# A change to a kernel

A Trainium2 kernel in raw Bass. Each change is traced through the code before it is run; then its result is given, and at the end why.

## The inputs

From the reference program:

~~~python
kernel_name = 'mk_hybrid_d1_jaxref_r8_d144c7'
~~~

The reference program's inputs, by name, type and shape:

~~~text
L0_attn_a_x: float32 [4, 1024, 128]
L0_attn_a_ln1_w: float32 [128]
L0_attn_a_ln1_b: float32 [128]
L0_attn_a_ln2_w: float32 [128]
L0_attn_a_ln2_b: float32 [128]
L0_attn_a_time_decay: float32 [128]
L0_attn_a_time_first: float32 [128]
L0_attn_a_tmk: float32 [128]
L0_attn_a_tmv: float32 [128]
L0_attn_a_tmr: float32 [128]
L0_attn_a_att_kw: float32 [128, 128]
L0_attn_a_att_vw: float32 [128, 128]
L0_attn_a_att_rw: float32 [128, 128]
L0_attn_a_att_ow: float32 [128, 128]
L0_attn_a_f_tmk: float32 [128]
L0_attn_a_f_tmr: float32 [128]
L0_attn_a_f_kw: float32 [512, 128]
L0_attn_a_f_rw: float32 [128, 128]
L0_attn_a_f_vw: float32 [128, 512]
L0_attn_b_Wq: float32 [128, 128]
L0_attn_b_bq: float32 [128]
L0_attn_b_Wk: float32 [128, 128]
L0_attn_b_bk: float32 [128]
L0_attn_b_Wv: float32 [128, 128]
L0_attn_b_bv: float32 [128]
L0_attn_b_Wo: float32 [128, 128]
L0_attn_b_bo: float32 [128]
L0_attn_b_gamma: float32 [128]
L0_attn_b_beta: float32 [128]
L0_attn_b_rel_bias: float32 [16, 32, 32]
L0_ffn_gate: float32 [128, 8]
L0_ffn_W1: float32 [8, 128, 256]
L0_ffn_b1: float32 [8, 256]
L0_ffn_W2: float32 [8, 256, 128]
L0_ffn_b2: float32 [8, 128]
~~~

## The kernel

This version passes the check below. Parts that the changes do not touch are left out, as marked.

~~~python
from contextlib import ExitStack
import numpy as np
import concourse.bass as bass
from concourse import mybir
F32 = mybir.dt.float32
BF16 = mybir.dt.bfloat16
F32R = mybir.dt.float32r
ALU = mybir.AluOpType
ACT = mybir.ActivationFunctionType
AX = mybir.AxisListType
P = 128
B, T, C = 4, 1024, 128
N = B * T
CH = 512
# ... lines 15 to 18 left out
NH, D = 16, 8
HG = 4
S = 32
SW = 17
EPS = 1e-5
NEG = -1.0e30
QK_ROWS = 6 * D
REL0 = QK_ROWS
MAX0 = REL0 + 3 * SW
ROWS = MAX0 + 3
VW = D + 1
VG = 8 * HG * VW
SCALE = D ** -0.5
GRID_SCALE = ((S - 1) / (T - 1)) ** 2
# ... lines 33 to 47 left out
class Steps:
    def __init__(self, sem, names):
        self.sem, self.names = sem, names
    def start(self, eng):
        eng.sem_inc(self.sem, len(self.names))
    def at(self, name, it):
        return it * len(self.names) + (self.names.index(name) + 1)
    def wait(self, eng, name, it):
        eng.wait_ge(self.sem, self.at(name, it))
def build(nc, x, w, out):
    with ExitStack() as ctx:
        def sb(name, shape, dt=F32):
            return ctx.enter_context(nc.sbuf_tensor(name, shape, dt))
        def sem(name):
            return ctx.enter_context(nc.semaphore(name))
        bank = [ctx.enter_context(nc.psum_tensor(f"bank{i}", [P, CH], F32)) for i in range(3)]
        psum_pair = [ctx.enter_context(nc.psum_tensor(f"pair{i}", [P, 2, CH], F32)) for i in range(2)]
        bank += [psum_pair[0][:, 0, :], psum_pair[0][:, 1, :], psum_pair[1][:, 0, :], psum_pair[1][:, 1, :]]
        bank.append(ctx.enter_context(nc.psum_tensor("bank7", [P, CH], F32)))
        bank = [b if i in (3, 4, 5, 6) else b[:, :] for i, b in enumerate(bank)]
        X = sb("X", [P, N])
        H = sb("H", [P, B * (T + 1) + CH + 1])
# ... lines 70 to 73 left out
        pick = sb("pick", [P, S], BF16)
# ... lines 75 to 93 left out
        XP = sb("XP", [P, N])
# ... lines 95 to 105 left out
        def cut(*dims, dt=F32):
            n = int(np.prod(dims))
            words = n if dt == F32 else (n + 1) // 2
            a = arena[:, used[0]:used[0] + words]
            used[0] += words
            assert used[0] <= ARENA, used
            if dt != F32:
                a = a.bitcast(dt)
            if len(dims) == 1:
                return a
            names = "abcd"[:len(dims)]
            return a.rearrange(f"p ({' '.join(names)}) -> p {' '.join(names)}",
                               **{k: v for k, v in zip(names[1:], dims[1:])})
# ... lines 119 to 122 left out
        def col(t, a, n=CH):
            return t[:, bass.ds(a, n)]
# ... lines 125 to 132 left out
        def apart(e):
            e.sem_inc(waits_met[e.engine], 1)
# ... lines 135 to 152 left out
        def layer_norm(tag, src, keep_first, double, affine, shifted, pe_first, dve_first):
# ... lines 154 to 194 left out
            def dve(e):
# ... lines 196 to 200 left out
                def step(ins):
                    n[0] += 1
                    ins.then_inc(dchain, 1)
                    e.wait_ge(dchain, n[0])
                e.wait_ge(summed, NCH)
                ve, sd, r1, t1, r2, r12 = (v[:, :] for v in var)
                step(e.tensor_scalar(ve, PV, EPS, None, ALU.add))
                e.wait_ge(rooted, 1)
                step(e.reciprocal(r1, sd))
                if double:
                    step(e.tensor_tensor(t1, PV, r1, ALU.mult))
                    step(e.tensor_tensor(t1, t1, r1, ALU.mult))
# ... lines 213 to 215 left out
                    step(e.tensor_tensor(r12, r1, r2, ALU.mult))
                parts = [r12] if double else [r1]
                if keep_first:
                    parts.append(r1)
                for s, r in enumerate(parts):
                    a, q = rp[:, s, :], lr[:, s, :]
                    step(e.tensor_copy(a, r))
                    step(e.tensor_tensor(q, r, a, ALU.subtract))
                    step(e.tensor_copy(a[32:64], q[32:64]))
                    step(e.tensor_copy(a[64:96], q[64:96]))
                    step(e.tensor_tensor(q[64:96], q[64:96], a[64:96], ALU.subtract))
                    last = e.tensor_copy(a[64:96], q[64:96])
                    if s == len(parts) - 1:
                        last.then_inc(scaled, 1)
                for c in range(NCH):
# ... lines 231 to 237 left out
                    ins = e.tensor_tensor(hc, xc, bank[3 + 2 * (c % 2)], ALU.mult)
                    ins.then_inc(normed, 1)
                    if keep_first:
                        e.tensor_tensor(XP[:, c * CH:(c + 1) * CH], xc, bank[4 + 2 * (c % 2)],
                                        ALU.mult).then_inc(normed, 1)
            def act(e):
# ... lines 244 to 253 left out
                if affine:
                    for c in range(NCH):
                        e.wait_ge(normed, scales * c + 1)
                        e.activation(H[:, hcol(c):hcol(c) + CH], TMP[c % 2], ACT.Identity,
                                     scale=vec(affine[0]), bias=vec(affine[1])).then_inc(done, 1)
# ... lines 259 to 264 left out
        def time_mix():
            wts = cut(3, P)
            wo = cut(P)
            wm = cut(3, 2, P)
            mix1 = cut(3)
            negw = cut(1)
            PP, AA, BB = cut(T + 1), cut(T + 1), cut(T + 1)
            EA, EX = [cut(4, CH), cut(4, CH)], [cut(4, CH), cut(4, CH)]
            EV, NV, SR = [[cut(CH), cut(CH)] for _ in range(3)]
            G1, G3, PM = [[cut(CH), cut(CH)] for _ in range(3)]
# ... lines 275 to 279 left out
            dve = Steps(sem("tm_dve"), [
# ... lines 281 to 283 left out
            act = Steps(sem("tm_act"), ["sg0", "sg1", "ex0", "ex1"])
            pool = Steps(sem("tm_pool"), ["c0", "c1", "g0", "h0", "den0", "g1", "h1", "den1"])
# ... lines 286 to 288 left out
            def f_pool(e):
                pool.start(e)
                with e.Fori(1, B + 1) as it:
                    for c in range(2):
                        dve.wait(e, f"m{c}", it)
                        act.wait(e, f"ex{c}", it - 1)
                        e.tensor_tensor(EA[c][:, 2, :], PP[:, c * CH:(c + 1) * CH], PM[c],
                                        ALU.subtract).then_inc(pool.sem, 1)
                    for c in range(2):
                        act.wait(e, f"ex{c}", it)
                        dve.wait(e, f"bb{c}", it)
                        e.tensor_tensor(G1[c], EX[c][:, 2, :], AA[:, c * CH:(c + 1) * CH],
                                        ALU.mult).then_inc(pool.sem, 1)
                        e.tensor_tensor(G3[c], EX[c][:, 2, :], BB[:, c * CH:(c + 1) * CH],
                                        ALU.mult).then_inc(pool.sem, 1)
                        pool.wait(e, f"h{c}", it)
                        e.tensor_tensor(G3[c], G3[c], EX[c][:, 3, :], ALU.add).then_inc(pool.sem, 1)
            def f_act(e):
# ... lines 307 to 309 left out
                with e.Fori(1, B + 1) as it:
# ... lines 311 to 320 left out
            def f_pe(e):
                e.wait_ge(ready, 3)
                def kvr_of(c, first):
                    for m in range(3):
                        for half in range(2):
                            last = e.matmul(bank[3 * c + m], wm[:, m, half, :], col(H, first - half),
                                            start=(half == 0), stop=(half == 1))
                    last.then_inc(kvr, 1)
                kvr_of(0, 1)
                with e.Fori(1, B + 1) as it:
                    at = it * (T + 1) - (T + 1)
                    dve.wait(e, "nv1", it - 1)
                    act.wait(e, "sg1", it - 1)
                    kvr_of(1, at + 1 + CH)
# ... lines 335 to 337 left out
                    kvr_of(0, at + 1 + T + 1)
                    dve.wait(e, "rw1", it)
                    e.matmul(bank[7], wo, PM[1], start=True, stop=True).then_inc(owd, 1)
            def f_dve(e):
# ... lines 342 to 346 left out
                e.tensor_scalar(mix1, vecs[:, TMK:TMR + 1], -1.0, 1.0, ALU.mult, ALU.add).then_inc(ready, 1)
                e.wait_ge(ready, 2)
                for m in range(3):
                    e.tensor_scalar(wm[:, m, 0, :], wts[:, m, :], vecs[:, TMK + m:TMK + m + 1], None, ALU.mult)
                    last = e.tensor_scalar(wm[:, m, 1, :], wts[:, m, :], mix1[:, m:m + 1], None, ALU.mult)
                last.then_inc(ready, 1)
                e.tensor_scalar(negw, negw, -1.0, None, ALU.mult).then_inc(ready, 1)
# ... lines 354 to 356 left out
                def inc(ins):
                    ins.then_inc(dve.sem, 1)
                with e.Fori(1, B + 1) as it:
# ... lines 360 to 362 left out
                    lo = [slice(c * CH, (c + 1) * CH) for c in range(2)]
                    hi = [slice(c * CH + 1, (c + 1) * CH + 1) for c in range(2)]
# ... lines 365 to 370 left out
                    for c in range(2):
                        w_(f"pp{c}")
                        inc(e.scalar_tensor_tensor(out=EA[c][:, 0, :], in0=PP[:, lo[c]], scalar=negw,
                                                   in1=PP[:, hi[c]], op0=ALU.add, op1=ALU.subtract))
                        inc(e.tensor_tensor(EA[c][:, 1, :], bank[3 * c], PP[:, hi[c]], ALU.subtract))
                        inc(e.scalar_tensor_tensor(out=PM[c], in0=bank[3 * c], scalar=u, in1=PP[:, lo[c]],
                                                   op0=ALU.add, op1=ALU.max))
                    for c in range(2):
                        w_(f"m{c}")
                        inc(e.scalar_tensor_tensor(out=EA[c][:, 3, :], in0=bank[3 * c], scalar=u, in1=PM[c],
                                                   op0=ALU.add, op1=ALU.subtract))
                    for c in range(2):
                        act.wait(e, f"ex{c}", it)
                        inc(e.tensor_tensor(EV[c], EX[c][:, 1, :], bank[3 * c + 1], ALU.mult))
                    for c in range(2):
                        w_("ev1" if c == 0 else "aa0")
                        inc(e.tensor_tensor_scan(AA[:, hi[c]], EX[c][:, 0, :], EV[c],
                                                 AA[:, c * CH:c * CH + 1], ALU.mult, ALU.add))
                        if c:
                            w_("bb0")
                        inc(e.tensor_tensor_scan(BB[:, hi[c]], EX[c][:, 0, :], EX[c][:, 1, :],
                                                 BB[:, c * CH:c * CH + 1], ALU.mult, ALU.add))
                        inc(e.tensor_tensor(NV[c], EX[c][:, 3, :], bank[3 * c + 1], ALU.mult))
# ... lines 394 to 399 left out
                    def ns(c):
                        w_(f"num{c}")
                        inc(e.tensor_tensor(NUM[c], NUM[c], SR[c], ALU.mult))
                    def rw(c):
                        w_(f"ns{c}")
                        inc(e.tensor_tensor(RW[c], NUM[c], DN[c], ALU.mult))
# ... lines 406 to 413 left out
                    for c in range(2):
                        e.wait_ge(owd, it * 2 + (c - 1))
                        xp = col(XP, xcol + c * CH)
# ... lines 417 to 420 left out
        def channel_mix(wait_h):
            wk, wr, wv = cut(FB * P), cut(P), cut(FB, P)
            mix1 = cut(2)
            TK, TR, XK, XR = [[cut(CH), cut(CH)] for _ in range(4)]
            R = [cut(FB, CH), cut(FB, CH)]
            Q = [cut(FB, CH), cut(FB, CH)]
            SR = [cut(CH), cut(CH)]
            KV = [cut(CH), cut(CH)]
            XS = [cut(CH), cut(CH)]
# ... lines 430 to 433 left out
            dve = Steps(sem("cm_dve"), ["tk0", "tr0", "xk0", "xr0", "tk1", "tr1", "xk1", "xr1",
                                        "sq0", "sq1", "kv0", "xa0", "kv1", "xa1"])
            act = Steps(sem("cm_act"), ["ra0", "rb0", "sg0", "ra1", "rb1", "sg1"])
            pool = Steps(sem("cm_pool"), ["xs0", "xs1", "sq0", "sq1"])
            def f_sp(e):
                tm_dve.wait(e, "x1", B)
                for dst, src in ((wk, w["f_kw"]), (wr, w["f_rw"]), (wv, w["f_vw"])):
                    e.dma_start(dst, src).then_inc(load, 16)
            def f_pe(e):
                e.wait_ge(load, 48)
                with e.Fori(1, B + 1) as it:
# ... lines 445 to 463 left out
            def f_act(e):
                act.start(e)
                with e.Fori(1, B + 1) as it:
# ... lines 467 to 476 left out
            def f_pool(e):
                tm_dve.wait(e, "x1", B)
                pool.start(e)
                with e.Fori(1, B + 1) as it:
                    for c in range(2):
                        at = it * T + (c * CH - T)
                        dve.wait(e, f"xa{c}", it - 1)
                        e.tensor_tensor(XS[c], col(X, at), col(XP, at), ALU.add).then_inc(pool.sem, 1)
                    for c in range(2):
                        act.wait(e, f"rb{c}", it)
                        e.tensor_tensor(Q[c][:, 2:4, :], R[c][:, 2:4, :], R[c][:, 2:4, :],
                                        ALU.mult).then_inc(pool.sem, 1)
            def f_dve(e):
                wait_h(e, NCH)
                e.tensor_scalar(mix1, vecs[:, FTMK:FTMR + 1], -1.0, 1.0, ALU.mult, ALU.add).then_inc(ready, 1)
                e.wait_ge(ready, 1)
                dve.start(e)
                def inc(ins):
                    ins.then_inc(dve.sem, 1)
                with e.Fori(1, B + 1) as it:
                    for c in range(2):
                        at = it * (T + 1) + (c * CH - T)
                        e.wait_ge(hidden, it * 6 + (3 * c - 6))
                        inc(e.tensor_scalar(TK[c], col(H, at - 1), mix1[:, 0:1], None, ALU.mult))
                        inc(e.tensor_scalar(TR[c], col(H, at - 1), mix1[:, 1:2], None, ALU.mult))
                        dve.wait(e, f"tk{c}", it)
                        inc(e.scalar_tensor_tensor(out=XK[c], in0=col(H, at), scalar=vec(FTMK), in1=TK[c],
                                                   op0=ALU.mult, op1=ALU.add))
                        dve.wait(e, f"tr{c}", it)
                        inc(e.scalar_tensor_tensor(out=XR[c], in0=col(H, at), scalar=vec(FTMR), in1=TR[c],
                                                   op0=ALU.mult, op1=ALU.add))
                    for c in range(2):
                        act.wait(e, f"ra{c}", it)
                        inc(e.tensor_tensor(Q[c][:, 0:2, :], R[c][:, 0:2, :], R[c][:, 0:2, :], ALU.mult))
                    for c in range(2):
                        at = it * T + (c * CH - T)
                        e.wait_ge(out_d, it * 2 + (c - 1))
                        act.wait(e, f"sg{c}", it)
                        inc(e.tensor_tensor(KV[c], bank[(2, 7)[c]], SR[c], ALU.mult))
                        dve.wait(e, f"kv{c}", it)
                        pool.wait(e, f"xs{c}", it)
                        inc(e.tensor_tensor(col(X, at), KV[c], XS[c], ALU.add))
# ... lines 519 to 521 left out
        def experts(tag, before, wait_h, last_stage):
            used[0] = OPERANDS
            w1, w2 = cut(E, HB * P), cut(E, HB, P)
            gw = cut(E)
            GT = cut(N + CH, dt=BF16)
            HGT = [cut(HB, CH), cut(HB, CH)]
            r0 = used[0]
            R = [cut(HB, CH), cut(HB, CH)]
            G3 = arena[:, r0:r0 + NBLK * P // 2].bitcast(BF16).rearrange("p (b n) -> p b n", b=NBLK)
            LP, PA, KA, O1, O2 = (cut(NBLK, E) for _ in range(5))
            m1, m2, m3 = cut(NBLK), cut(NBLK), cut(NBLK)
# ... lines 533 to 552 left out
            def f_sp(e):
# ... lines 554 to 556 left out
                if last_stage:
                    stored = sem("stored")
                    with e.Fori(1, NCH + 1) as it:
                        e.wait_ge(added, it + AHEAD)
                        e.dma_start(out[:, bass.ds(it * CH - CH, CH)], col(X, it * CH - CH)).then_inc(stored, 16)
                    e.wait_ge(stored, 16 * NCH)
            def f_pool(e):
# ... lines 564 to 568 left out
                for k, (x_, hi, lo) in enumerate(((w1, w1_hi, w1_lo), (w2, w2_hi, w2_lo))):
                    e.wait_ge(w_hi, k + 1)
                    e.tensor_tensor(lo[:], x_, hi[:].bitcast(F32), ALU.subtract).then_inc(w_split, 1)
                e.wait_ge(logit, 1)
                for c in range(NCH):
                    r = slice(c * CH, (c + 1) * CH)
                    e.wait_ge(hi_in, c + 1)
                    e.tensor_tensor(h_lo[:, r], H[:, r], h_hi[:, r].bitcast(F32), ALU.subtract).then_inc(in_split, 1)
# ... lines 577 to 579 left out
            def f_pe(e):
# ... lines 581 to 592 left out
                def z(s, at, ex):
                    e.matmul(bank[1 + s], pick_e[:, ex:ex + 1].to_broadcast([P, P]), col(GT, at),
                             start=True, stop=True)
                    for k in range(HB):
                        ks = slice(k * P, (k + 1) * P)
                        e.matmul(psum_pair[s][:, k, :], w1_hi[:, ex, ks], col(h_hi, at), start=True, stop=False)
                        e.matmul(psum_pair[s][:, k, :], w1_hi[:, ex, ks], col(h_lo, at), start=False, stop=False)
                        m = e.matmul(psum_pair[s][:, k, :], w1_lo[:, ex, ks], col(h_hi, at), start=False, stop=True)
# ... lines 601 to 610 left out
                with e.Fori(1, NCH // 2 + 1) as it:
                    for cc in range(2):
                        yb = bank[(0, 7)[cc]]
                        at = it * 2 * CH + (cc - 2) * CH
                        for ex in range(E):
# ... lines 616 to 618 left out
                            if ex + LEAD < E:
                                z((ex + LEAD) % 2, at, ex + LEAD)
                            else:
                                z((ex + LEAD) % 2, at + CH, ex + LEAD - E)
                            if ex == 0:
                                e.wait_ge(added, it * 2 + (cc - 2) + AHEAD - 1)
                                for k in range(3):
                                    e.matmul(yb, b2p[:, k, :], col(GT, at), start=(k == 0), stop=False)
# ... lines 627 to 635 left out
            def f_act(e):
                e.wait_ge(load, n_load)
                e.activation(w1_hi[:], w1, ACT.Copy).then_inc(w_hi, 1)
                e.activation(w2_hi[:], w2, ACT.Copy).then_inc(w_hi, 1)
                for c in range(NCH):
                    wait_h(e, c + 1)
                    r = slice(c * CH, (c + 1) * CH)
                    e.activation(h_hi[:, r], H[:, r], ACT.Copy).then_inc(hi_in, 1)
# ... lines 644 to 647 left out
                def relu(s, ex):
                    e.wait_ge(z_done, s + 1)
                    e.wait_ge(gated, s - 1 + AHEAD)
                    for k in range(HB):
                        ins = e.activation(R[ex % 2][:, k, :], psum_pair[ex % 2][:, k, :], ACT.Relu,
                                           bias=b1[:, ex * HB + k:ex * HB + k + 1])
                    ins.then_inc(relu_d, 1)
                relu(0, 0)
                with e.Fori(1, NCH // 2 + 1) as it:
                    for cc in range(2):
                        for ex in range(E):
# ... lines 659 to 662 left out
                            e.activation(HG_HI[:, ex % 4], HGT[ex % 2], ACT.Copy).then_inc(hi_done, 1)
            N_GATE = 2 + 16 + 5
            def f_dve(e):
                n = [0]
                def step(ins, dep=True):
                    n[0] += 1
                    ins.then_inc(chain, 1)
# ... lines 670 to 672 left out
                if tag == "f1":
# ... lines 674 to 676 left out
                    def st(ins):
                        cnt[0] += 1
                        ins.then_inc(b2c, 1)
                        e.wait_ge(b2c, cnt[0])
                    st(e.tensor_copy(b2p[:, :, :], b2rep[:, :, :]))
                    st(e.tensor_tensor(b2t[:, :, :], b2rep[:, 1:3, :], b2p[:, 1:3, :], ALU.subtract))
                    st(e.tensor_copy(b2p[:, 1:3, :], b2t[:, :, :]))
                    st(e.tensor_tensor(b2t[:, 1, :], b2t[:, 1, :], b2p[:, 2, :], ALU.subtract))
                    st(e.tensor_copy(b2p[:, 2, :], b2t[:, 1, :]))
# ... lines 686 to 690 left out
                step(e.tensor_tensor(LP, lg, over(m1), ALU.subtract))
# ... lines 692 to 694 left out
                step(e.tensor_tensor(KA, KA, tie_b, ALU.mult))
                step(e.tensor_reduce(m2, KA, AX.X, ALU.max))
                step(e.tensor_tensor(O1, KA, over(m2), ALU.is_equal))
                step(e.scalar_tensor_tensor(out=LP, in0=O1, scalar=-2.0, in1=PA, op0=ALU.mult, op1=ALU.add))
                step(e.tensor_reduce(m1, LP, AX.X, ALU.max))
                step(e.tensor_tensor(KA, LP, over(m1), ALU.is_ge))
                step(e.tensor_tensor(KA, KA, tie_b, ALU.mult))
# ... lines 702 to 704 left out
                step(e.tensor_tensor(PA, PA, O1, ALU.mult))
                step(e.tensor_reduce(m3, PA, AX.X, ALU.add))
                step(e.reciprocal(m1, m3))
                step(e.tensor_tensor(PA, PA, over(m1), ALU.mult))
                e.wait_ge(zero, 1)
                step(e.tensor_copy(G3[:, :, 0:E], PA))
                step(e.tensor_tensor(KA, PA, G3[:, :, 0:E], ALU.subtract))
                step(e.tensor_copy(G3[:, :, E:2 * E], KA))
                step(e.tensor_tensor(LP, KA, G3[:, :, E:2 * E], ALU.subtract))
# ... lines 714 to 721 left out
                def gate(s, ex):
# ... lines 723 to 725 left out
                    e.tensor_tensor(HGT[ex % 2], R[ex % 2],
                                    bank[1 + ex % 2].unsqueeze(1).to_broadcast([P, HB, CH]),
                                    ALU.mult).then_inc(gated, 1)
# ... lines 729 to 732 left out
                def body(it, first):
                    for cc in range(2):
                        for ex in range(E):
# ... lines 736 to 739 left out
                            e.tensor_tensor(HG_LO[:, ex % 4], HGT[ex % 2], HG_HI[:, ex % 4].bitcast(F32),
                                            ALU.subtract).then_inc(lo_done, 1)
# ... lines 742 to 745 left out
                with e.Fori(2, NCH // 2 + 1) as it:
# ... lines 747 to 755 left out
        scr_q = nc.dram_tensor("scratch_q_parts", (B, 3, 2, P, CH), BF16, kind="Internal").ap()
        scr_k = nc.dram_tensor("scratch_k_parts", (B, 3, P, T), BF16, kind="Internal").ap()
        scr_v = nc.dram_tensor("scratch_values", (B, HG, P, VG), F32, kind="Internal").ap()
        scr_rel = nc.dram_tensor("scratch_bias_parts", (HG, 3, HG, S, T), BF16, kind="Internal").ap()
        scr_max = nc.dram_tensor("scratch_max_parts", (HG, 3, HG * 8, P), BF16, kind="Internal").ap()
        def attention(before, wait_h):
            QL = cut(HG, 2, HG, CH, dt=BF16)
            QU = cut(HG, HG, CH, dt=BF16)
            KK = cut(HG, HG, T, dt=BF16)
            VS = cut(HG, VG + 32)
            wqkv, wo = cut(3, P), cut(P)
            grid, rel = cut(T), cut(NH * S)
            bqs = cut(1)
            VA = cut(HG, 8, HG * VW)
            dump = [cut(CH, dt=BF16), cut(CH, dt=BF16)]
            NM = [cut(2, HG, 4), cut(2, HG, 4)]
            PF = [cut(HG, 4), cut(HG, 4)]
            NF, NR = cut(P), cut(P)
            N3 = [cut(3, P, dt=BF16), cut(3, P, dt=BF16)]
# ... lines 775 to 782 stand in the diff
            ATT = H[:, 0:T].rearrange("p (k c) -> p k c", k=8)
            ATTT = H[:, T:2 * T]
            OS = [H[:, 2 * T + i * CH:2 * T + (i + 1) * CH] for i in range(2)]
            load = sem("at_weights")
            const_rows = sem("at_key_rows")
# ... lines 788 to 800 stand in the diff
            ring_free = sem("at_ring_free")
            pm_ready = sem("at_maxima_ready")
            nm_chain = sem("at_max_chain")
            nm_ready = sem("at_max_parts_ready")
            nm_stored = sem("at_max_parts_stored")
            nm_loaded = [sem(f"at_slot{i}_max_rows_loaded") for i in range(HG)]
            sc_ready = sem("at_scores_ready")
            exp_done = sem("at_exp_done")
            pv_done = sem("at_pv_done")
            os_done = sem("at_out_copied")
            rc_done = sem("at_recip_done")
            RING = 3
            PRO = 2 * (len(PIECES) + 1)
            IPB = HG * (len(PIECES) + 3) + 4
            def step(hg, with_max, before_=None):
                ev, left = [], list(PIECES) if with_max else []
                for i in range(NP_):
                    for half in range(2):
                        t = 2 * i + half
# ... lines 820 to 822 left out
                        for _ in range((3, 2)[half]):
# ... lines 824 to 867 left out
            TOTAL = PRO + HEAD_ITEMS + (B - 1) * IPB + LAST_ITEMS
# ... lines 869 to 874 left out
            def over_batches(eng, head, body):
                head()
                with eng.Fori(1, B) as it:
                    body(it, False)
                body(B, True)
            def load_slot(e, b, hg):
                bs = bass.ds(b, 1)
                rows = slice(hg * 32, (hg + 1) * 32)
                def move(dst, src):
                    e.dma_start(dst, src).then_inc(slot_ld[hg], 16)
                for part, row, reps in ((0, 0, 3), (1, 3 * D, 2), (2, 5 * D, 1)):
                    dst = slice(row, row + reps * D)
                    for half in range(2):
                        src = scr_q[bs, part, half, rows, :].rearrange("o (d j) n -> o d (j n)", j=HG)
                        if reps > 1:
                            src = src.to_broadcast([reps, D, HG * CH])
                        else:
                            src = src.rearrange("o d n -> (o d) n")
                        move(QL[dst, hg, half, :, :].rearrange("p j n -> p (j n)"), src)
                        if half:
                            move(QU[dst, hg, :, :].rearrange("p j n -> p (j n)"), src)
                    src = scr_k[bs, 0:reps, rows, :].rearrange("o t (d j) n -> (o t) d (j n)", j=HG)
                    move(KK[dst, hg, :, :].rearrange("p j n -> p (j n)"), src)
                e.dma_start(VS[:, hg, 0:VG], scr_v[bs, hg, :, :].rearrange("o p n -> (o p) n"))\
                    .then_inc(slot_ld[hg], 16)
            def send_maxima(e, n, slot, par):
                e.wait_ge(nm_ready, n + 1)
                e.dma_start(scr_max[slot].rearrange("t r i -> r t i"), N3[par][0:32]).then_inc(nm_stored, 16)
                e.wait_ge(nm_stored, n * 16 + 16)
                rows = scr_max[slot].rearrange("t r i -> t (r i)")
# ... lines 905 to 910 stand in the diff
                                 (rel[0:S], w["rel"].rearrange("i h j -> i (h j)"))):
                    e.dma_start(dst, src).then_inc(load, 16)
                for s in range(HG):
# ... lines 914 to 941 stand in the diff
                    send_maxima(e, n, n, n % 2)
                def body(it, last):
                    for hg in range(HG):
                        if not last or hg < 2:
                            send_maxima(e, it * HG + (hg - 2), (hg + 2) % HG, hg % 2)
                        if not last:
                            e.wait_ge(pv_done, it * 40 + (10 * hg + 10 + NPB - 40))
                            load_slot(e, it, hg)
                over_batches(e, lambda: None, body)
            def f_pool(e):
# ... lines 952 to 985 stand in the diff
                        pe_s.wait(e, f"t{c}", it - 1)
# ... lines 987 to 999 stand in the diff
                    for kind, arg, g, db, n in LAST if last and hg else BODY:
                        if (kind, arg, g) == ("turn_out", half, hg):
                            return item_no(it, n) + 1 - db * IPB
                def copy_out(it, hg, half, last=False):
                    e.wait_ge(pv_done, it * 40 + (10 * hg + HALF_END[half] + 1 + NPB - 40))
                    e.wait_ge(ring_ready, turned(it, hg - 1, half, last and hg > 1) if hg else turned(it, HG - 1, half) - IPB)
                    e.activation(OS[half], bank[7], ACT.Copy).then_inc(os_done, 1)
                def exps(it, hg, ts, with_copy=True, last=False):
                    for t in ts:
                        i, h = t // 2, t % 2
                        wid = max(p[3] + p[2] for p in PACKS[i])
                        e.wait_ge(sc_ready, it * 80 + (20 * hg + t + 1 - 80))
                        e.wait_ge(pv_done, it * 40 + (10 * hg + i + 1 - 40))
                        e.activation(PR[(10 * hg + i) % NPB][:, 2 * h:2 * h + 2, 0:wid],
                                     psum_pair[t % 2][:, :, 0:wid], ACT.Exp).then_inc(exp_done, 1)
                        if t == 2 * HALF_END[0] + 3:
                            copy_out(it, hg, 0, last)
                        if t == 1 and with_copy:
                            if hg:
                                copy_out(it, hg - 1, 1, last)
                            else:
                                copy_out(it - 1, HG - 1, 1)
                def body(it, last):
                    exps(it, 0, range(HEAD_T, 2 * NP_), last=last)
                    for hg in range(1, HG):
                        exps(it, hg, range(2 * NP_), last=last)
                    if last:
                        copy_out(it, HG - 1, 1, last)
                    else:
                        exps(it + 1, 0, range(HEAD_T))
                over_batches(e, lambda: exps(1, 0, range(HEAD_T), False), body)
            def f_pe(e):
                before(e)
# ... lines 1033 to 1044 stand in the diff
                    for c in range(2):
                        for k, bk in enumerate((bank[c], bank[(2, 7)[c]], bank[3 + c])):
                            act_s.wait(e, f"{'qkv'[k]}{c}", it - 1)
                            e.matmul(bk, wqkv[:, k, :], col(H, it * T + (c * CH - T)),
                                     start=True, stop=True).then_inc(pe_s.sem, 1)
                    for c in range(2):
                        act_s.wait(e, f"v{c}", it)
                        act_s.wait(e, f"va{c}", it - 1)
                        for i in range(4):
                            m = e.transpose(bank[5 + c][:, i * P:(i + 1) * P], VT[c][:, i * P:(i + 1) * P],
                                            ident[:, :])
                        m.then_inc(pe_s.sem, 1)
                act_s.wait(e, "va1", B)
                e.wait_ge(const_rows, 16 * HG)
                e.wait_ge(rel_ld, 16 * 9 * HG)
                def piece(slot, p, bk):
                    j, qb, k0, n, _ = p
                    q = slice(qb % 4 * P, qb % 4 * P + P)
                    lhs = QL[0:MAX0, slot, qb // 4, j, q] if k0 == 0 else QU[0:MAX0, slot, j, q]
                    return e.matmul(bk[:, 0:n], lhs, KK[0:MAX0, slot, j, k0:k0 + n], start=True, stop=True)
# ... lines 1065 to 1080 left out
                def run(events, it0):
                    first_item = min(v[4] for v in events)
                    for kind, arg, hg, db, local in events:
# ... lines 1084 to 1097 left out
                        elif kind == "scores":
                            e.wait_ge(exp_done, it * 80 + (20 * hg + arg - 1 + 2 - 80))
                            for kb, n0, n, c0 in PACKS[arg // 2]:
                                diagonal = kb * P == n0
                                for jj in range(2):
                                    j = 2 * (arg % 2) + jj
                                    q = slice(n0 % CH, n0 % CH + n)
                                    rhs = QL[0:ROWS, hg, n0 // CH, j, q] if kb < 4 else QU[0:ROWS, hg, j, q]
# ... lines 1106 to 1113 left out
                        elif kind == "pv":
                            e.wait_ge(exp_done, it * 80 + (20 * hg + 2 * arg + 2 + 2 - 80))
                            first = arg in (0, HALF_END[0] + 1)
                            if first:
                                half = int(arg > 0)
                                e.wait_ge(os_done, it * (2 * HG) + (2 * hg + half + 1 - 2 * HG))
# ... lines 1120 to 1124 left out
                                                 PR[(10 * hg + arg) % NPB][:, j, c0:c0 + n],
                                                 start=first, stop=arg in HALF_END,
                                                 skip_group_check=True)
                            m.then_inc(pv_done, 1)
                        elif kind == "turn_out":
                            e.wait_ge(os_done, it * (2 * HG) + (2 * hg + arg + 2 - 2 * HG))
                            for i in range(4):
                                m = e.transpose(bk[:, i * P:(i + 1) * P], OS[arg][:, i * P:(i + 1) * P],
                                                ident[:, :])
                            m.then_inc(ring_ready, 1)
                        elif kind == "turn_att":
                            e.wait_ge(ring_free, item_no(it0, item_of(events, "turn_out", 1) + 1))
                            for i in range(4):
                                m = e.transpose(bk[:, i * P:(i + 1) * P], ATT[:, 4 * arg + i, :], ident[:, :])
                            m.then_inc(ring_ready, 1)
                        elif kind == "out":
                            e.wait_ge(ring_free, item_no(it0, item_of(events, "turn_att", arg) + 1))
                            e.matmul(bk, wo, ATTT[:, arg * CH:(arg + 1) * CH], start=True, stop=True)\
                                .then_inc(ring_ready, 1)
# ... lines 1144 to 1174 stand in the diff
                        e.tensor_reduce(PF[par][:, j, qb - 4:qb - 3], bk[:, 0:n], AX.X, ALU.max).then_inc(ring_free, 1)
                        return
                    apart(e)
                    e.tensor_tensor_reduce(dump[no % 2][:, 0:n], bk[:, 0:n], mask[:, CH - n:CH], 1.0, 1e8 * NEG,
                                           ALU.add, ALU.max, NM[par][:, qb // 4, j, qb % 4:qb % 4 + 1]).then_inc(ring_free, 1)
                def combine(par, after):
                    e.wait_ge(ring_free, after)
                    e.tensor_tensor(NM[par][:, 1], NM[par][:, 1], PF[par], ALU.max).then_inc(pm_ready, 1)
                def maxima(n, par, bk, after):
                    if not isinstance(n, int) or n >= 2:
                        e.wait_ge(nm_stored, n * 16 - 16)
                    e.tensor_scalar(NF[0:32], bk[0:32, 0:P], -1.0, None, ALU.mult).then_inc(ring_free, 1)
                    e.wait_ge(ring_free, after)
                    e.tensor_copy(N3[par][0:32, 0, :], NF[0:32]).then_inc(nm_chain, 1)
                    e.wait_ge(nm_chain, n * 3 + 1)
                    e.tensor_tensor(NR[0:32], NF[0:32], N3[par][0:32, 0, :], ALU.subtract).then_inc(nm_chain, 1)
                    e.wait_ge(nm_chain, n * 3 + 2)
                    e.tensor_copy(N3[par][0:32, 1, :], NR[0:32]).then_inc(nm_chain, 1)
                    e.wait_ge(nm_chain, n * 3 + 3)
                    e.tensor_tensor(N3[par][0:32, 2, :], NR[0:32], N3[par][0:32, 1, :], ALU.subtract)\
# ... lines 1195 to 1207 left out
                def run(events, it0):
                    for kind, arg, hg, db, local in events:
# ... lines 1210 to 1221 left out
                        elif kind == "turn_out":
# ... lines 1223 to 1226 left out
                            e.tensor_tensor(o.rearrange("p k (j d) -> p k j d", j=HG), v[:, :, :, 0:D],
                                            RC[arg].unsqueeze(3).to_broadcast([P, 4, HG, D]), ALU.mult)\
# ... lines 1229 to 1239 left out
        def zero_first(e):
            for b in range(B):
                e.memset(H[:, b * (T + 1):b * (T + 1) + 1], 0.0)
            e.memset(H[:, B * (T + 1):], 0.0).then_inc(s_hz, 1)
# ... lines 1244 to 1255 left out
        def after_tm(e):
            tm_dve.wait(e, "x1", B)
        used[0] = 0
        h2 = layer_norm("ln2", XP, False, False, (LN2W, LN2B), True, after_tm, lambda e: None)
        cm_dve = channel_mix(h2)
        def after_cm(e):
            cm_dve.wait(e, "xa1", B)
# ... lines 1263 to 1294 left out
def shape_constants():
# ... lines 1296 to 1298 left out
    pick = np.zeros((P, S), np.float32)
    pick_e = np.zeros((P, E), np.float32)
    for p in range(3):
        pick[p * S:(p + 1) * S] = np.eye(S)
# ... lines 1303 to 1305 left out
    k = (T - 1) // (S - 1)
    m = np.zeros((T, S), np.float32)
    for n in range(T - 1):
        m[n, n // k] += k - n % k
        m[n, min(n // k + 1, S - 1)] += n % k
    keys = np.zeros((3 * SW + 3, T), np.float32)
    for p in range(3):
        keys[p * SW:(p + 1) * SW, :T // 2] = m[:T // 2, :SW].T
        keys[p * SW:(p + 1) * SW, T // 2:] = m[T // 2:, S - SW:].T
    keys[3 * SW:] = 1.0
# ... lines 1316 to 1322 left out
def layouts(inp):
# ... lines 1324 to 1327 left out
    t = {
# ... lines 1329 to 1345 left out
        "rel": a[Bt + "rel_bias"].transpose(1, 0, 2),
    }
    return {k: np.ascontiguousarray(v) for k, v in t.items()}
def kernel(**inputs):
# ... lines 1350 to 1362 left out
    return np.ascontiguousarray(r.results[0]["out"].T).reshape(B, T, C)
~~~

## The check

Each version is built for the chip and then run in the instruction-level simulator with its race detector on. The run must end, and the outputs must be finite and agree with the reference within bounds. A version can fail by a data race, a semaphore race, a deadlock, NaN or inf, wrong values, a read of memory that it has not written, or a refusal by the build. The simulator fills memory that was never written with NaN and refuses most reads of bytes that still belong to an earlier tile. The race detector takes semaphore waits and drains, with what follows from them, as order. Queue order serves between TensorE's matmuls and transposes, except in the row-tile case below; on another engine it does not order a compute instruction's write after an earlier compute instruction's read, whatever the distance. It also counts as data races, when nothing orders them, two engines on one PSUM bank and 32-partition quadrant, reads included; two matmuls from different row tiles of one tiling mode into one bank and quadrant; and two Pool instructions in which different Q7 cores both read or both write the same 16 partitions, the cores being counted from each operand's start partition. A wait on an engine's compute instruction covers its earlier compute instructions. Most reads of SBUF or PSUM bytes last written under another tensor's name are refused, padding included.

## Change 1, to the kernel above

~~~diff
--- before.py
+++ after.py
@@ -775,8 +775,8 @@
             RC = [cut(4, HG), cut(4, HG)]
             QF, KF, QR, KR = (XC[:, i * T:(i + 1) * T] for i in range(4))
             half_ = 3 * T // 2
-            Q3 = XP[:, 0:half_].bitcast(BF16).rearrange("p (a n) -> p a n", a=3)
-            K3 = XP[:, half_:2 * half_].bitcast(BF16).rearrange("p (a n) -> p a n", a=3)
+            Q3, K3 = ([m.bitcast(BF16).rearrange("p (a n) -> p a n", a=3) for m in (XP[:, at:at + half_], cut(half_))]
+                      for at in (0, half_))
             VT = [XP[:, 2 * half_ + i * CH:2 * half_ + (i + 1) * CH] for i in range(2)]
             PR = [b_[:, i * 4 * CH:(i + 1) * 4 * CH].rearrange("p (j n) -> p j n", j=HG)
                   for b_ in (XC, XP) for i in range(2)]
@@ -788,13 +788,14 @@
             prep = sem("at_prepared")
             rel_mm = sem("at_rel_product")
             rel_ch = sem("at_rel_chain")
-            rel_st = sem("at_rel_stored")
+            rel_out = sem("at_rel_copied")
+            rel_st = [sem(f"at_rel{i}_stored") for i in range(2)]
             rel_ld = sem("at_rel_loaded")
             pe_s = Steps(sem("at_pe"), ["q0", "k0", "v0", "q1", "k1", "v1", "t0", "t1"])
             act_s = Steps(sem("at_act"), ["q0", "k0", "v0", "q1", "k1", "v1", "va0", "va1"])
-            dve_s = Steps(sem("at_dve"), ["c1", "r1", "c2", "c3"])
-            pool_s = Steps(sem("at_pool"), ["c1", "r1", "c2", "c3"])
-            stored = sem("at_parts_stored")
+            dve_s = Steps(sem("at_dve"), ["q1", "k1", "qr", "kr", "q2", "k2", "q3", "k3"])
+            stored = [sem(f"at_parts{i}_stored") for i in range(2)]
+            v_stored = sem("at_values_stored")
             slot_ld = [sem(f"at_slot{i}_loaded") for i in range(HG)]
             SLOT = 16 * 13
             ring_ready = sem("at_ring_ready")
@@ -905,6 +906,10 @@
                 e.dma_start(QL[MAX0:ROWS, slot].rearrange("p a j n -> p (a j n)"), rows).then_inc(nm_loaded[slot], 16)
                 e.dma_start(QU[MAX0:ROWS, slot].rearrange("p j n -> p (j n)"), rows[:, HG * CH:])\
                     .then_inc(nm_loaded[slot], 16)
+            def all_stored(e):
+                e.wait_ge(stored[0], 16 * B)
+                e.wait_ge(stored[1], 16 * B)
+                e.wait_ge(v_stored, 16 * B)
             def f_sp(e):
                 before(e)
                 for dst, src in ((wqkv, w["wqkv"]), (wo, w["wo"]), (grid[0:S], w["grid_t"]),
@@ -914,28 +919,22 @@
                     e.dma_start(KK[REL0:ROWS, s, :, :], w["key_rows"].unsqueeze(1).to_broadcast([3 * SW + 3, HG, T]))\
                         .then_inc(const_rows, 16)
                 for hg in range(HG):
-                    e.wait_ge(rel_ch, 5 * hg + 5)
-                    e.dma_start(scr_rel[hg].rearrange("t j s n -> (j s) t n"), Q3).then_inc(rel_st, 16)
-                    e.wait_ge(rel_st, 16 * hg + 16)
-                    for p in range(3):
-                        rows = slice(REL0 + p * SW, REL0 + (p + 1) * SW)
-                        for half in range(2):
-                            e.dma_start(QL[rows, hg, half, :, :], scr_rel[hg, p, :, 0:SW, half * CH:(half + 1) * CH]
-                                        .rearrange("j s n -> s j n")).then_inc(rel_ld, 16)
-                        e.dma_start(QU[rows, hg, :, :], scr_rel[hg, p, :, S - SW:S, CH:T]
-                                    .rearrange("j s n -> s j n")).then_inc(rel_ld, 16)
-                with e.Fori(1, B + 1) as it:
-                    bs = bass.ds(it - 1, 1)
-                    dve_s.wait(e, "c3", it)
-                    e.dma_start(scr_q[bs].rearrange("o t a p n -> (o p) (t a) n"),
-                                Q3.rearrange("p t (a n) -> p (t a) n", a=2)).then_inc(stored, 16)
-                    pool_s.wait(e, "c3", it)
-                    e.dma_start(scr_k[bs].rearrange("o t p n -> (o p) t n"), K3).then_inc(stored, 16)
-                    act_s.wait(e, "va1", it)
-                    e.dma_start(scr_v[bs].rearrange("o g p n -> (o p) g n"),
-                                VA.rearrange("p g k n -> p g (k n)"))\
-                        .then_inc(stored, 16)
-                e.wait_ge(stored, 48 * B)
+                    e.wait_ge(rel_ch, 4 * hg + 4)
+                    e.dma_start(scr_rel[hg].rearrange("t j s n -> (j s) t n"), (Q3, K3)[hg % 2][0])\
+                        .then_inc(rel_st[hg % 2], 16)
+                with e.Fori(1, B // 2 + 1) as it2:
+                    for bb in range(2):
+                        it = it2 * 2 + (bb - 1)
+                        bs = bass.ds(it - 1, 1)
+                        dve_s.wait(e, "q3", it)
+                        e.dma_start(scr_q[bs].rearrange("o t a p n -> (o p) (t a) n"),
+                                    Q3[bb].rearrange("p t (a n) -> p (t a) n", a=2)).then_inc(stored[bb], 16)
+                        dve_s.wait(e, "k3", it)
+                        e.dma_start(scr_k[bs].rearrange("o t p n -> (o p) t n"), K3[bb]).then_inc(stored[bb], 16)
+                        act_s.wait(e, "va1", it)
+                        e.dma_start(scr_v[bs].rearrange("o g p n -> (o p) g n"),
+                                    VA.rearrange("p g k n -> p g (k n)")).then_inc(v_stored, 16)
+                all_stored(e)
                 for hg in range(HG):
                     load_slot(e, 0, hg)
                 for n in range(2):
@@ -952,34 +951,43 @@
                 before(e)
                 e.memset(VS[:, :, VG:VG + 32], 0.0)
                 e.memset(VA.rearrange("p g k n -> p (g k n)")[:, D::VW], 1.0).then_inc(prep, 1)
-                pool_s.start(e)
-                with e.Fori(1, B + 1) as it:
-                    act_s.wait(e, "k1", it)
-                    e.wait_ge(stored, it * 48 - 48)
-                    apart(e)
-                    e.tensor_scalar(K3[:, 0, :], KF, 1.0, None, ALU.mult).then_inc(pool_s.sem, 1)
-                    pool_s.wait(e, "c1", it)
-                    e.tensor_tensor(KR, KF, K3[:, 0, :], ALU.subtract).then_inc(pool_s.sem, 1)
-                    pool_s.wait(e, "r1", it)
-                    apart(e)
-                    e.tensor_scalar(K3[:, 1, :], KR, 1.0, None, ALU.mult).then_inc(pool_s.sem, 1)
-                    pool_s.wait(e, "c2", it)
-                    e.tensor_tensor(K3[:, 2, :], KR, K3[:, 1, :], ALU.subtract).then_inc(pool_s.sem, 1)
             def f_act(e):
                 before(e)
                 e.wait_ge(s_const, n_const)
                 e.activation(bqs, bqk[:, 0:1], ACT.Copy, scale=SCALE).then_inc(prep, 1)
                 e.wait_ge(prep, 2)
-                e.wait_ge(rel_st, 16 * HG)
+                def copy_grid(hg):
+                    e.wait_ge(rel_mm, hg + 1)
+                    if hg >= 2:
+                        e.wait_ge(rel_ch, 4 * hg - 6)
+                    for c in range(2):
+                        ins = e.activation((QF, KF)[hg % 2][:, c * CH:(c + 1) * CH], bank[c + 3 * (hg % 2)], ACT.Copy,
+                                           scale=GRID_SCALE)
+                    ins.then_inc(rel_out, 1)
+                def load_grid(hg):
+                    e.wait_ge(rel_st[hg % 2], 16 * (hg // 2) + 16)
+                    for p in range(3):
+                        rows = slice(REL0 + p * SW, REL0 + (p + 1) * SW)
+                        for half in range(2):
+                            e.dma_start(QL[rows, hg, half, :, :], scr_rel[hg, p, :, 0:SW, half * CH:(half + 1) * CH]
+                                        .rearrange("j s n -> s j n")).then_inc(rel_ld, 16)
+                        e.dma_start(QU[rows, hg, :, :], scr_rel[hg, p, :, S - SW:S, CH:T]
+                                    .rearrange("j s n -> s j n")).then_inc(rel_ld, 16)
+                copy_grid(0)
+                copy_grid(1)
+                for hg in range(HG):
+                    if hg + 2 < HG:
+                        copy_grid(hg + 2)
+                    load_grid(hg)
                 act_s.start(e)
                 with e.Fori(1, B + 1) as it:
                     for c in range(2):
                         r = slice(c * CH, (c + 1) * CH)
                         pe_s.wait(e, f"q{c}", it)
-                        dve_s.wait(e, "r1", it - 1)
+                        dve_s.wait(e, "qr", it - 1)
                         e.activation(QF[:, r], bank[c], ACT.Identity, bias=bqs, scale=SCALE).then_inc(act_s.sem, 1)
                         pe_s.wait(e, f"k{c}", it)
-                        pool_s.wait(e, "r1", it - 1)
+                        dve_s.wait(e, "kr", it - 1)
                         e.activation(KF[:, r], bank[(2, 7)[c]], ACT.Identity, bias=bqk[:, 1:2])\
                             .then_inc(act_s.sem, 1)
                         pe_s.wait(e, f"v{c}", it)
@@ -987,13 +995,13 @@
                         e.activation(VT[c], bank[3 + c], ACT.Identity, bias=vec(BV)).then_inc(act_s.sem, 1)
                     for c in range(2):
                         pe_s.wait(e, f"t{c}", it)
-                        e.wait_ge(stored, it * 48 - 48)
+                        e.wait_ge(v_stored, it * 16 - 16)
                         for i in range(4):
                             src = bank[5 + c][:, i * P:(i + 1) * P].rearrange("p (g j d) -> p g j d", g=HG, j=HG)
                             dst = VA[:, :, 4 * c + i, :].rearrange("p g (j w) -> p g j w", w=VW)[:, :, :, 0:D]
                             ins = e.activation(dst, src, ACT.Copy)
                         ins.then_inc(act_s.sem, 1)
-                e.wait_ge(stored, 48 * B)
+                all_stored(e)
                 e.sem_inc(exp_done, 2)
                 e.sem_inc(os_done, 1)
                 def turned(it, hg, half, last=False):
@@ -1033,12 +1041,12 @@
                 e.wait_ge(load, 64)
                 for hg in range(HG):
                     for c in range(2):
-                        if hg:
-                            e.wait_ge(rel_ch, 5 * hg - 4)
-                        m = e.matmul(bank[c], rel[0:S, hg * P:(hg + 1) * P], grid[0:S, c * CH:(c + 1) * CH],
+                        if hg >= 2:
+                            e.wait_ge(rel_out, hg - 1)
+                        m = e.matmul(bank[c + 3 * (hg % 2)], rel[0:S, hg * P:(hg + 1) * P], grid[0:S, c * CH:(c + 1) * CH],
                                      start=True, stop=True)
                     m.then_inc(rel_mm, 1)
-                e.wait_ge(rel_ch, 5 * HG - 4)
+                e.wait_ge(rel_out, HG)
                 wait_h(e, NCH)
                 pe_s.start(e)
                 with e.Fori(1, B + 1) as it:
@@ -1144,31 +1152,41 @@
                 over_batches(e, lambda: run(HEAD, 1), lambda it, last: run(LAST if last else BODY, it))
             def f_dve(e):
                 for hg in range(HG):
-                    e.wait_ge(rel_mm, hg + 1)
-                    if hg:
-                        e.wait_ge(rel_st, 16 * hg)
-                    for c in range(2):
-                        ins = e.tensor_scalar(QF[:, c * CH:(c + 1) * CH], bank[c], GRID_SCALE, None, ALU.mult)
-                    ins.then_inc(rel_ch, 1)
-                    e.wait_ge(rel_ch, 5 * hg + 1)
-                    e.tensor_copy(Q3[:, 0, :], QF).then_inc(rel_ch, 1)
-                    e.wait_ge(rel_ch, 5 * hg + 2)
-                    e.tensor_tensor(QR, QF, Q3[:, 0, :], ALU.subtract).then_inc(rel_ch, 1)
-                    e.wait_ge(rel_ch, 5 * hg + 3)
-                    e.tensor_copy(Q3[:, 1, :], QR).then_inc(rel_ch, 1)
-                    e.wait_ge(rel_ch, 5 * hg + 4)
-                    e.tensor_tensor(Q3[:, 2, :], QR, Q3[:, 1, :], ALU.subtract).then_inc(rel_ch, 1)
+                    full, rest_, parts = ((QF, QR, Q3), (KF, KR, K3))[hg % 2]
+                    parts = parts[0]
+                    e.wait_ge(rel_out, hg + 1)
+                    if hg >= 2:
+                        e.wait_ge(rel_st[hg % 2], 16)
+                    e.tensor_copy(parts[:, 0, :], full).then_inc(rel_ch, 1)
+                    e.wait_ge(rel_ch, 4 * hg + 1)
+                    e.tensor_tensor(rest_, full, parts[:, 0, :], ALU.subtract).then_inc(rel_ch, 1)
+                    e.wait_ge(rel_ch, 4 * hg + 2)
+                    e.tensor_copy(parts[:, 1, :], rest_).then_inc(rel_ch, 1)
+                    e.wait_ge(rel_ch, 4 * hg + 3)
+                    e.tensor_tensor(parts[:, 2, :], rest_, parts[:, 1, :], ALU.subtract).then_inc(rel_ch, 1)
                 dve_s.start(e)
-                with e.Fori(1, B + 1) as it:
-                    act_s.wait(e, "q1", it)
-                    e.wait_ge(stored, it * 48 - 48)
-                    e.tensor_copy(Q3[:, 0, :], QF).then_inc(dve_s.sem, 1)
-                    dve_s.wait(e, "c1", it)
-                    e.tensor_tensor(QR, QF, Q3[:, 0, :], ALU.subtract).then_inc(dve_s.sem, 1)
-                    dve_s.wait(e, "r1", it)
-                    e.tensor_copy(Q3[:, 1, :], QR).then_inc(dve_s.sem, 1)
-                    dve_s.wait(e, "c2", it)
-                    e.tensor_tensor(Q3[:, 2, :], QR, Q3[:, 1, :], ALU.subtract).then_inc(dve_s.sem, 1)
+                for st in rel_st:
+                    e.wait_ge(st, 16 * HG // 2)
+                with e.Fori(1, B // 2 + 1) as it2:
+                    for bb in range(2):
+                        it = it2 * 2 + (bb - 1)
+                        act_s.wait(e, "q1", it)
+                        e.wait_ge(stored[bb], it2 * 32 - 32)
+                        e.tensor_copy(Q3[bb][:, 0, :], QF).then_inc(dve_s.sem, 1)
+                        act_s.wait(e, "k1", it)
+                        e.tensor_copy(K3[bb][:, 0, :], KF).then_inc(dve_s.sem, 1)
+                        dve_s.wait(e, "q1", it)
+                        e.tensor_tensor(QR, QF, Q3[bb][:, 0, :], ALU.subtract).then_inc(dve_s.sem, 1)
+                        dve_s.wait(e, "k1", it)
+                        e.tensor_tensor(KR, KF, K3[bb][:, 0, :], ALU.subtract).then_inc(dve_s.sem, 1)
+                        dve_s.wait(e, "qr", it)
+                        e.tensor_copy(Q3[bb][:, 1, :], QR).then_inc(dve_s.sem, 1)
+                        dve_s.wait(e, "kr", it)
+                        e.tensor_copy(K3[bb][:, 1, :], KR).then_inc(dve_s.sem, 1)
+                        dve_s.wait(e, "q2", it)
+                        e.tensor_tensor(Q3[bb][:, 2, :], QR, Q3[bb][:, 1, :], ALU.subtract).then_inc(dve_s.sem, 1)
+                        dve_s.wait(e, "k2", it)
+                        e.tensor_tensor(K3[bb][:, 2, :], KR, K3[bb][:, 1, :], ALU.subtract).then_inc(dve_s.sem, 1)
                 def piece(p, par, bk, no):
                     j, qb, k0, n, diag = p
                     if not diag:
~~~

### Trace

1. Hunks in order.
 - 775: Q3 and K3 become lists of two. Entry 0 is XP words 0:1536 and 1536:3072; entry 1 is a new arena cut of 1536 words each.
 - 788: `rel_out`, `rel_st[2]`, `stored[2]` and `v_stored` are added; `dve_s` gets eight names; `pool_s` goes.
 - 905: `all_stored` is added.
 - 914: SP only stores the rel grids; its main loop is split by two.
 - 952: Pool loses the K split. ACT gains `copy_grid` (bank to QF/KF) and `load_grid` (DMAs into QL/QU).
 - 987: the VA wait moves to `v_stored`.
 - 1033: PE's rel product uses banks 0,1 for even hg and 3,4 for odd hg.
 - 1144: DVE splits rel grids from QF/KF, then splits both Q and K.

2. Shapes. The comprehension runs `at` = 0 and 1536, and each entry is 3072 bf16 seen as 3 x 1024. `Q3[bb].rearrange("p t (a n) -> p (t a) n", a=2)` gives 6 x 512, which fits scr_q. The arena grows by 3072 words (12 KiB). ARENA and the starting offset are left out, so no total can be formed.

3. Rel counts. DVE makes four increments per hg. hg 0: copy=1, subtract=2, copy=3, subtract=4; SP waits `4 * hg + 4` = 4. ACT overwrites QF for hg 2 after `rel_ch` >= 2, when both QF reads have ended. For hg 3 it waits >= 6, which covers both KF reads. DVE hg 2 waits `rel_st[0]` >= 16 before rewriting Q3[0], and hg 3 does the same on `rel_st[1]`. QR is rewritten after `rel_ch` >= 9, past hg 0's last read. These agree.

4. rel_st as a semaphore. Its second increment cannot be issued before DVE hg 2 has seen 16, so full counts are never mixed. `load_grid` waits 16,16,32,32 and issues nine DMAs per hg; PE waits `16 * 9 * HG`. Can ACT deadlock? `copy_grid(2)` needs rel_mm 3, PE needs rel_out 1, and ACT gave that in `copy_grid(0)`. No cycle.

5. Entering the main loop. DVE starts `dve_s` at 8, so ACT's waits for qr (3) and kr (4) at trip 0 pass. Are the last QF and KF reads complete by then? QF's last read precedes the wait for 11, and KF's precedes the wait for 15, both before `dve_s.start(e)`. The final KR read and K3[0] store are covered by `e.wait_ge(st, 16 * HG // 2)` = 32.

6. Main trips. Names q1,k1,qr,kr,q2,k2,q3,k3 match issue order. it=1 uses pair 0, it=2 pair 1. it=3 has it2=2 and waits `stored[0]` >= 32, exactly its two DMAs. it=4 does likewise on pair 1. QR is rewritten after q1 of the same trip, which covers the earlier q3. KR is covered by k1 in the same way. ACT's rewrites of QF/KF follow qr/kr of it-1. The end totals are 64, 64 and 64, as `all_stored` asks.

7. Removed Pool block. Its waits on `stored` and `act_s` go with it, and no shown line waits on `pool_s`. VA's ones still come through `prep`. ACT may read PSUM, and its scale equals the old DVE scale. PR's reuse of XC/XP follows `all_stored`, which depends on the last QR/KR reads.

8. PE banks within rel. hg 0 writes 0,1; hg 1 writes 3,4; hg 2 waits rel_out 1; hg 3 waits rel_out 2. `e.wait_ge(rel_out, HG)` then frees all four banks before QKV. Among the rel products the order holds.

9. What held banks 3,4 before hg 1? The layer norm's DVE reads bank 3: `e.tensor_tensor(hc, xc, bank[3 + 2 * (c % 2)], ALU.mult)`. With NCH = 8, c=6 reads bank 3 and c=7 reads bank 5. The old code used only banks 0,1 here, and from hg 1 waited `rel_ch`, which DVE raises after its norm. The new code has `if hg >= 2: e.wait_ge(rel_out, hg - 1)`, so hg 1 has nothing but `before(e)` and `e.wait_ge(load, 64)`. `wait_h(e, NCH)` comes only after all rel products.

10. Could another path order it? The load DMAs need `before` on SP, and the later separate `wait_h` suggests `before` does not include the norm. PE's own last norm broadcast, c=7 into bank 5, would need only c=5's read finished. The hg 1 product has no ACT or DVE wait, so DVE's c=6 read of bank 3 and PE's write appear unordered. The PSUM page of the Trainium skill says two engines on one bank and quadrant must be kept apart. PE's norm lines (154 to 194) and the call of `attention` are left out, so a closing wait there cannot be excluded.

11. ACT writing XC words. ACT waits on `normed` per chunk when `affine` is set, which would order DVE's XC reads ahead of QF/KF. The call is not printed. DVE's new writes to K3[0] follow `rel_out`, hence ACT's and PE's `before`.

12. Weighing. The rel and main handshakes close by count. The one place with no printed closing line is hg 1's product into bank 3, ahead of `wait_h`, against the norm's DVE read. The forecast is a PSUM data race there, held with moderate confidence because the norm's PE code is hidden.

Verdict before the run: it fails with a data race (chance of passing: 42 in 100).

### Result

The version failed with a data race.

~~~text
PsumBankConflict: PSUM bank conflict (core 0): DVE READ(pair0) and the earlier PE WRITE(pair0) both use PSUM bank 3, partitions 0-31, and nothing orders them: the earlier instruction is PE instruction #1398 and engine DVE is only synchronized with PE instructions through #1391.
Prior Instruction I-3293 :  PE Matmult out=[dt.float32@pair0_set:[[1024, 128], [1, 512]]] in=[dt.float32@arena_set+22272:[[30720, 32], [1, 512]], dt.float32@arena_set+23424:[[30720, 32], [1, 128]]] start_tensor_calc=True stop_tensor_calc=True tile_size=(32, 128) tile_position=(0, 0) 
Current Instruction I-7685 : DVE TensorTensor wait:S[ln4_done]>=5 out=[dt.float32@ln_scratch_set+1024:[[2048, 128], [1, 512]]] in=[dt.float32@XC_set+3072:[[4096, 128], [1, 512]], dt.float32@pair0_set:[[1024, 128], [1, 512]]] op=AluOpType.mult  update:S[ln4_normed]++1
~~~

## Trying a fix

Steps 9 and 10 found this fault. PE #1398 is the 32-row rel product into `pair0`, bank 3. DVE's multiply reads `XC_set+3072`, which is 6 * 512, so c=6. One repair is to order that read before hg 1's product; moving `wait_h(e, NCH)` there also protects bank 4.

~~~diff
--- before.py
+++ after.py
@@ -1041,4 +1041,6 @@
                 e.wait_ge(load, 64)
                 for hg in range(HG):
+                    if hg == 1:
+                        wait_h(e, NCH)
                     for c in range(2):
                         if hg >= 2:
@@ -1048,5 +1050,4 @@
                     m.then_inc(rel_mm, 1)
                 e.wait_ge(rel_out, HG)
-                wait_h(e, NCH)
                 pe_s.start(e)
                 with e.Fori(1, B + 1) as it:
~~~

The norm's final ACT write follows `normed`, so `wait_h` for all chunks likely covers DVE's reads of banks 3 and 5. hg 0 still runs ahead in banks 0 and 1. The norm appears to need no rel product, so the earlier wait should close no cycle, and its later effect on QKV remains. No count or space changes. The main risk is a second race in the split grids or the new parts buffers, though their printed handshakes agree. Chance of passing: 84 in 100.

The patched version passed the check.

The pass confirms that ordering hg 1's product after the norm removes the race; the patched version was not run on a chip. It is a cure. It waits for all chunks, more than the chunk-6 read needs, and gives up the overlap of hg 1 with the norm's tail; hg 2 and hg 3 already waited on `rel_out`, which ACT raises in `copy_grid(0)` and `copy_grid(1)`. In the printed norm lines bank 4 is read only under `keep_first`, and that argument is not printed for this norm. The code of `wait_h` is left out too, so what it covers was guessed at, as "likely" says.

## Why change 1 failed

The deciding rule, in the message and on the PSUM page of the Trainium skill, is that two engines on one bank and quadrant need an order, reads included. Before the change the rel product used banks 0 and 1 alone, and the QKV product into bank 3 stood after `wait_h(e, NCH)`.

A chip could be harmed, depending on timing: overlap raises `PSUM_COLLISION` with wrong reads, and an earlier write replaces the scale outright.

The trace in hindsight. Steps 9 and 10 decided it: they took the same bank, norm chunk, product and missing wait as the message shows. Step 10 rested on left-out lines and could not exclude a closing wait in PE's norm code or in `before`; the message settles that doubt, since it gives the write as the earlier access and says that nothing orders the two. Step 11 made its order for XC depend on `affine` being set; the wait on `ln4_done` and the output in `ln_scratch` fit that. Step 2 left the arena total open; the build finished, so the space sufficed.

To carry over. When a change spreads a product over more PSUM banks, look for which other engine last read or wrote each added bank, in an earlier phase too, and check that some order, by a wait there or through other waits, puts that access before the first new matmul into that bank.
